# Two modulated layers: linear attention, experts, anchor attention, feed-forward network

A Trainium2 kernel in raw Bass, and a series of changes to it. Each change is traced through the code, then its result is given.

The kernel runs a setup once and then a body for each of the four batches: three trips of a `Fori` loop on each engine, and a last call with `more` false. Each engine has its own block; it counts its finished jobs on semaphores, and the others wait for a job through `now(job, b)` or `before(job, b)`. In the setup, weights go through `stage` and are split into a rounded part and a remainder, which `three` multiplies as three matmuls. Buffers such as `tmp`, `vout` and `ring` hold setup data first and working data later, and the eight banks of `ps` are shared by all stages, so counts such as `u_pe`, `u_dve`, `u_lo` and `u_act` order their reuse. In each batch a flag computed from the feed-forward weights' remainders selects, through `pe.If_eq(inexact, 0)`, whether the feed-forward matmuls include the product with the weight remainder.

## The inputs

The reference program's inputs, by name, type and shape:

~~~text
L0_attn_J: float32 [4, 1024, 128]
L0_attn_W_Q: float32 [128, 128]
L0_attn_W_K: float32 [128, 128]
L0_attn_gamma: float32 [128]
L0_attn_beta: float32 [128]
L0_ffn_gate_w: float32 [8, 128]
L0_ffn_gate_b: float32 [8]
L0_ffn_w1: float32 [8, 128, 512]
L0_ffn_b1: float32 [8, 512]
L0_ffn_w2: float32 [8, 512, 128]
L0_ffn_b2: float32 [8, 128]
L0_c: float32 [4, 128]
L0_wmod: float32 [128, 768]
L1_attn_W_emb: float32 [2048, 128]
L1_attn_W_anchor: float32 [64, 64]
L1_attn_W_out: float32 [128, 1024]
L1_attn_b_out: float32 [128]
L1_ffn_w1_w: float32 [512, 128]
L1_ffn_w1_s: float32 [512]
L1_ffn_w2_w: float32 [512, 128]
L1_ffn_w2_s: float32 [512]
L1_ffn_h1_w: float32 [512, 512]
L1_ffn_h1_s: float32 [512]
L1_ffn_h2_w: float32 [512, 512]
L1_ffn_h2_s: float32 [512]
L1_ffn_w3_w: float32 [128, 512]
L1_ffn_w3_s: float32 [128]
L1_c: float32 [4, 128]
L1_wmod: float32 [128, 768]
~~~

## The kernel

This version passes the check below. Parts that the changes do not touch are left out, as marked.

~~~python
from contextlib import ExitStack
import concourse.bass as bass
from concourse import mybir
ALU = mybir.AluOpType
ACT = mybir.ActivationFunctionType
F32 = mybir.dt.float32
F32R = mybir.dt.float32r
X = mybir.AxisListType.X
B, N, D = 4, 1024, 128
T = N // 128
G, GT = 2, 4
GW = GT * 128
E, HC = 8, 4
H, DH, A = 16, 64, 64
AC = H * A // 128
EPS = 1e-5
ACT_HI = (0, 2)
NC0, NC1 = 3, 5
NCOL = NC0 + NC1
C1B0, SB0, GB0, GA1, GABO, C1B1, SB1, GBS3 = range(NCOL)
R_C1A0, R_SA0, R_GG, R_GBETA, R_C1A1, R_SA1 = range(6)
TINY = 2.938737e-39
PREP_STEPS, MAIN_STEPS = 21, 94
# ... lines 24 to 28 left out
    def credit(self):
        return len(self.jobs) * self.by
    def now(self, job, b):
        return self.sem, ((b + 1) * len(self.jobs) + self.at[job] + 1) * self.by
    def before(self, job, b):
        return self.sem, (b * len(self.jobs) + self.at[job] + 1) * self.by
    def raise_(self, job):
        assert self.jobs[self.raised % len(self.jobs)] == job, (job, self.jobs[self.raised])
        self.raised += 1
        return self.sem, self.by
def build(nc, ins, out):
    ctx = ExitStack()
    with ctx:
        def sb(name, shape, dt=F32):
            return ctx.enter_context(nc.sbuf_tensor(name, shape, dt))
        def sem(name):
            return ctx.enter_context(nc.semaphore(name))
# ... lines 46 to 108 left out
        ps = ctx.enter_context(nc.psum_tensor("ps", [128, 8, 512], F32))
        scratch = nc.dram_tensor("rows_by_batch", (B, 6 * 128), F32, kind="Internal").ap()
        def f(ap):
            return ap.bitcast(F32)
# ... lines 113 to 195 left out
        EMB = 5632
        block = ctx.enter_context(nc.Block())
        def by_tile(ap):
            return ap.rearrange("(p t) d -> p t d", t=T)
        @block.sync
        def _(sp):
# ... lines 202 to 208 left out
            sp.dma_start(cmat[0:B, 1, :], ins["beta"].partition_broadcast(B)).then_inc(l_ln, 16)
            sp.dma_start(wm[:, 768:1536], ins["wmod"][:, 768:1536]).then_inc(l_mod1, 16)
            for dst, src in [(vout[:, 0:128], ins["W_K"]), (vout[:, 128:256], ins["W_Q"]),
                             (vout[:, 256:256 + E], ins["gate_w"]), (nmax[:, 0:1], ins["b_out"]),
# ... lines 213 to 228 left out
            sp.dma_start(xb[64:128, :, :], ins["w_out"][:, 8:16, :]).then_inc(l_emb, 16)
            sp.wait_ge(u_dve, 1)
            sp.dma_start(by_row[:, 4:6, :], rows[0:B, 4:6, :]).then_inc(l_scr1, 16)
            sp.dma_start(misc[64:128, :, :].rearrange("p a (h d) -> p (a h) d", d=128), ins["w_out"][:, 0:8, :])\
                .then_inc(l_emb, 16)
            sp.wait_ge(l_scr1, 16)
            sp.dma_start(rows[:, 4:6, :], first[4:6].partition_broadcast(128)).then_inc(l_rows1, 16)
            sp.wait_ge(u_lo, 4)
            sp.dma_start(stage[:, EMB:EMB + 2048], ins["w_emb"]).then_inc(l_emb, 16)
            sp.dma_start(stage[0:64, EMB + 2048:EMB + 2048 + A], ins["w_anchor"]).then_inc(l_emb, 16)
# ... lines 239 to 255 left out
        def _(pool):
            gp = nc.gpsimd
            oh = tmp[0:32, :, :].rearrange("p a n -> p (a n)")
            gp.memset(ident[:, :], 0.0).then_inc(u_pool, 1)
            gp.memset(oh, 0.0).then_inc(u_pool, 1)
            gp.memset(ones[:, :], 1.0).then_inc(u_pool, 1)
            gp.memset(neghalf[:, :], -0.5).then_inc(u_pool, 1)
            for e in range(E):
                gp.memset(order[:, e:e + 1], float(E - e)).then_inc(u_pool, 1)
            pool.wait_ge(u_pool, 12)
            gp.affine_select(out=ident[:, :], in_=ident[:, :], compare_op=ALU.not_equal, fill=1.0, base=0,
                             pattern=[[-1, 128]], channel_multiplier=1).then_inc(u_pool, 1)
            for base in (0, -H):
                v = oh.rearrange("p (h a) -> p h a", h=H)
                gp.affine_select(out=v, in_=v, compare_op=ALU.not_equal, fill=1.0, base=base,
                                 pattern=[[-1, H], [0, A]], channel_multiplier=1).then_inc(u_pool, 1)
                pool.wait_ge(u_pool, 14 if base == 0 else 15)
            def rstd(k, n, b):
                pool.wait_ge(*var[k].now(k, b))
                gp.tensor_tensor(rs[:, 0:n], ve[:, 0:n], neghalf[:, 0:n], ALU.pow).then_inc(*root[k].raise_(k))
# ... lines 276 to 291 left out
            def prepare_2(b):
                rstd("L0i", T, b)
                pool.wait_ge(*norm["L0i"].now("L0i", b))
                gp.tensor_tensor(hn[:, :, :], hn[:, :, :], rows[:, R_GG, :].unsqueeze(1).broadcast_to([128, T, 128]),
                                 ALU.mult).then_inc(*pool_x.raise_("gamma"))
                pool.wait_ge(*pool_x.now("gamma", b))
                gp.tensor_tensor(xa[:, :, :], xa[:, :, :], hn[:, :, :], ALU.add).then_inc(*pool_x.raise_("x"))
                rstd("L0b", T, b)
            def batch(b, more):
                acc = hn[:, GT:T, :].rearrange("p t d -> p (t d)")
                for n in ns:
                    if n % E:
                        pool.wait_ge(*dve_gated.now(n, b))
                        if n % E > 1:
                            pool.wait_ge(*pool_acc.now(n - 1, b))
                        gp.tensor_tensor(acc, acc, tmp[:, n % 2, :], ALU.add).then_inc(*pool_acc.raise_(n))
                    if n == 10:
                        rstd(("L1a", 0), GT, b)
# ... lines 310 to 331 left out
            pool.wait_ge(u_hi, 7)
            gp.tensor_tensor(w[:, 1, :], stage[:, at:at + n], f(w[:, 0, :]), ALU.subtract).then_inc(u_lo, 1)
            pool.wait_ge(l_rows1, 16)
            with pool.Fori(0, B - 1) as b:
# ... lines 336 to 338 left out
        def _(act):
            sc = nc.scalar
            def copy(dst, src, scale=1.0):
                return sc.activation(dst, src, ACT.Copy, scale=scale)
            act.wait_ge(l_mod, 32)
            sc.activation(lsum[:, 0:8].rearrange("p (l b) -> p l b", l=2), cols[:, :].rearrange("p (l b) -> p l b", l=2), ACT.Silu)\
                .then_inc(u_act, 1)
            def expert_hi(q):
                act.wait_ge(l_moe[q], 16)
                w, o = (w1, q) if q < 2 else (w2, q - 2)
                copy(w[:, 0, o * 2048:(o + 1) * 2048], stage[:, q * 2048:(q + 1) * 2048]).then_inc(u_hi, 1)
            expert_hi(0)
            expert_hi(1)
            def col(j):
                return cols[:, j:j + 1]
            def load_table(func):
                sc.activation(unused[:, :], ones[:, :], func)
            def from_psum(bank, dst, ev, job, func=ACT.Copy, **kw):
                sc.activation(dst, ps[:, bank, :], func, **kw).then_inc(*ev.raise_(job))
# ... lines 358 to 366 left out
            def prepare_1b(b):
                act.wait_ge(*pe_prep.now("gram", b))
                copy(gs[:, :], ps[:, 6, 0:128]).then_inc(*act_prep.raise_("gram"))
            def prepare_2(b):
                act.wait_ge(*act_gb.before(1, b))
                load_cols(0, b)
                act.wait_ge(*dve_hT.before(("ffn", 1), b))
                for g in gs2:
                    act.wait_ge(*pe_prep.now(("h1T", g), b))
                    from_psum(g, misc[:, g, :], act_prep, ("h1T", g), ACT.Identity, scale=col(C1B0), bias=col(SB0))
            def gates(step, g, b):
                if step == "th":
                    act.wait_ge(*dve_gap.now(g, b))
                    sc.activation(th[:, :], gap[:, :], ACT.Tanh, scale=0.5).then_inc(*act_gate.raise_(("th", g)))
                else:
                    act.wait_ge(*pe_gate.now(("wT", g), b))
                    copy(wT[:, g, :], ps[0:32, 1, :]).then_inc(*act_gate.raise_(("wT", g)))
            def attnT_out(t, b):
                if t == 0:
                    act.wait_ge(*pe_out.now(2 * E - 1, b))
                for h in range(2):
                    act.wait_ge(*pe_attnT.now((t, h), b))
                    copy(attnT[:, 4 * h:4 * h + 4, t * 128:(t + 1) * 128],
                         ps[:, h, :].rearrange("p (k n) -> p k n", k=4)).then_inc(*act_attnT.raise_((t, h)))
            def hidden(g, part, b):
                def rounded_product(c):
# ... lines 393 to 418 left out
            def out_y(g, b):
                act.wait_ge(*pe_ffn.now((g, "y"), b))
                from_psum(7, tmp[:, g, :], act_y, ("F", g), ACT.Copy, scale=col(GBS3))
            def batch(b, more):
# ... lines 423 to 483 left out
                for g in gs2:
                    act.wait_ge(*pe_fin.now(("O", g), b))
                    from_psum(2 + g, tmp[:, g, :], act_y, ("A", g), ACT.Identity, scale=col(GA1), bias=col(GABO))
                    if g:
                        act.wait_ge(*pe_res.now(("h3T", 0), b))
                        act.wait_ge(*pe_fin.now("s", b))
                        from_psum(0, misc[:, 0, :], act_h3T, 0, ACT.Identity, scale=col(C1B1), bias=col(SB1))
                if more:
                    prepare_1(b + 1)
# ... lines 493 to 495 left out
                act.wait_ge(*pe_res.now(("h3T", 1), b))
                from_psum(0, misc[:, 1, :], act_h3T, 1, ACT.Identity, scale=col(C1B1), bias=col(SB1))
                load_table(ACT.Gelu)
                hidden(0, "h1", b)
# ... lines 500 to 505 left out
                if more:
                    prepare_2(b + 1)
                hidden(1, "h2", b)
                if more:
                    gates("th", 0, b + 1)
                out_y(1, b)
            def spread(n, b):
                act.wait_ge(*pe_wb.now(n, b))
                act.wait_ge(*(dve_gated.now(n - 2, b) if n >= 2 else dve_hT.now(("moe", n), b)))
                from_psum(0, misc[:, n % 2, :], act_wb, n)
            prepare_1(0)
            expert_hi(2)
            prepare_1b(0)
            expert_hi(3)
            act.wait_ge(u_pe, 4)
            act.wait_ge(u_dve, 2)
            copy(tmp[:, :, :], ps[:, 6:8, :], scale=DH ** -0.5).then_inc(u_act, 1)
            act.wait_ge(u_act, 2)
            copy(anch[:, 0, :], tmp[:, :, :].rearrange("p a n -> p (a n)")).then_inc(u_act, 1)
            act.wait_ge(l_l1, 16)
            for w, at, n in L1_PARTS:
                copy(w[:, 0, :], stage[:, at:at + n]).then_inc(u_hi, 1)
            act.wait_ge(u_pe, 5)
            copy(vout[:, :], ps[:, 2:6, :].rearrange("p a n -> p (a n)")).then_inc(u_act, 1)
            prepare_2(0)
            gates("th", 0, 0)
            act.wait_ge(u_lo, 9)
            with act.Fori(0, B - 1) as b:
                batch(b, True)
            batch(B - 1, False)
        @block.vector
        def _(dve):
            v = nc.vector
            flat = "p a n -> p (a n)"
            chain = [0]
            u_chain = sem("setup_chain")
            def link(ins_):
                chain[0] += 1
                ins_.then_inc(u_chain, 1)
                dve.wait_ge(u_chain, chain[0])
# ... lines 546 to 550 left out
            def settle_alone(own, ins_):
                settle(own, ins_)
                v.memset(pad[:, :], 0.0)
            def layer_norm_stats(own, k, srcs):
                n = len(srcs)
                for i, s in enumerate(srcs):
                    last = v.bn_stats(stats[:, i, :], s)
                settle_alone(own, last)
                for i in range(n):
                    last = v.bn_aggr(mv[:, i, :], stats[:, i, :])
                settle(own, last)
                v.tensor_scalar(ve[:, 0:n], mv[:, 0:n, 1], EPS, None, ALU.add).then_inc(*var[k].raise_(k))
            def layer_norm_apply(own, k, srcs, dst):
                dve.wait_ge(*root[k].now(k, own[1]))
                for i, s in enumerate(srcs):
                    last = v.tensor_scalar(dst[:, i, :], s, mv[:, i, 0:1], rs[:, i:i + 1],
                                           ALU.subtract, ALU.mult)
                last.then_inc(*norm[k].raise_(k))
            def layer_norm(own, k, srcs, dst):
                layer_norm_stats(own, k, srcs)
                layer_norm_apply(own, k, srcs, dst)
            def tiles(x, g):
                return [x[:, t, :] for t in range(g * GT, (g + 1) * GT)]
            def split(own, dst_hi, dst_lo, src, ev, job):
                settle(own, v.tensor_copy(dst_hi, src))
                v.tensor_tensor(dst_lo, src, f(dst_hi), ALU.subtract).then_inc(*ev.raise_(job))
            def prepare_1(b, part):
                own, x = (prep_step, b), tiles(xa, 0) + tiles(xa, 1)
# ... lines 579 to 584 left out
            def prepare_2(b):
                dve.wait_ge(*pe_prep.now("P", b))
                v.scalar_tensor_tensor(pmat[:, :], ps[:, 7, 0:128], D ** -0.5, ident[:, :], ALU.mult, ALU.add)\
                    .then_inc(*dve_p.raise_("P"))
            def prepare_3(b, part):
                own = (prep_step, b)
                jn = [ps[:, g, t * 128:(t + 1) * 128] for g in gs2 for t in range(GT)]
                if part == "stats":
                    for g in gs2:
                        dve.wait_ge(*pe_prep.now(("jn", g), b))
                    layer_norm_stats(own, "L0i", jn)
                    return
                layer_norm_apply(own, "L0i", jn, hn)
            def prepare_4(b, part):
                own, x = (prep_step, b), tiles(xa, 0) + tiles(xa, 1)
                if part == "stats":
                    dve.wait_ge(*pool_x.now("x", b))
                    layer_norm_stats(own, "L0b", x)
                else:
                    layer_norm_apply(own, "L0b", x, hn)
            def prepare_5(b):
                own = (prep_step, b)
                dve.wait_ge(*pe_ffn.before((1, "b", 3), b))
                for g in gs2:
                    dve.wait_ge(*act_prep.now(("h1T", g), b))
                    split(own, hT[:, 0, g, :], hT[:, 1, g, :], misc[:, g, :], dve_hT, ("moe", g))
            def gates(g, b, step):
                own = (step, b)
                def over_e(ap):
                    return ap.unsqueeze(2).broadcast_to([128, GT, E])
                dve.wait_ge(*pe_gate.now(("gate", g), b))
                settle_alone(own, v.tensor_tensor(gt[:, :, :], ps[:, 1, 0:GT * E].rearrange("p (t e) -> p t e", t=GT),
                                                  gateb[:, :].unsqueeze(1).broadcast_to([128, GT, E]), ALU.add))
                for t in range(GT):
                    last = v.max(top[:, t, :], gt[:, t, :])
                settle(own, last)
                if g:
                    dve.wait_ge(*act_gate.now(("th", 0), b))
                v.tensor_tensor(gap[:, :], top[:, :, 0], top[:, :, 1], ALU.subtract)\
                    .then_inc(*dve_gap.raise_(g))
                v.tensor_tensor(above[:, :, :], gt[:, :, :], over_e(top[:, :, 1]), ALU.is_gt)
                settle(own, v.tensor_tensor(equal[:, :, :], gt[:, :, :], over_e(top[:, :, 1]), ALU.is_equal))
                settle_alone(own, v.tensor_tensor(equal[:, :, :], equal[:, :, :],
                                                  order[:, :].unsqueeze(1).broadcast_to([128, GT, E]), ALU.mult))
                for t in range(GT):
                    last = v.max(tops[:, t, :], equal[:, t, :])
                settle(own, last)
                v.tensor_tensor(wa[:, 0, :], top[:, :, 0], top[:, :, 1], ALU.is_gt)
                settle(own, v.tensor_tensor(wa[:, 1, :], tops[:, :, 0], tops[:, :, 1], ALU.subtract))
                settle(own, v.tensor_tensor(wa[:, 0, :], wa[:, 0, :], wa[:, 1, :], ALU.mult))
                settle(own, v.tensor_tensor(wa[:, 0, :], wa[:, 0, :], tops[:, :, 1], ALU.add))
                settle(own, v.tensor_tensor(equal[:, :, :], equal[:, :, :], over_e(wa[:, 0, :]), ALU.is_ge))
                dve.wait_ge(*act_gate.now(("th", g), b))
                v.tensor_scalar(wa[:, 0, :], th[:, :], 0.5, 0.5, ALU.mult, ALU.add)
                settle(own, v.tensor_scalar(wa[:, 1, :], th[:, :], -0.5, 0.5, ALU.mult, ALU.add))
                v.tensor_tensor(above[:, :, :], above[:, :, :], over_e(wa[:, 0, :]), ALU.mult)
                settle(own, v.tensor_tensor(equal[:, :, :], equal[:, :, :], over_e(wa[:, 1, :]), ALU.mult))
                settle(own, v.tensor_tensor(above[:, :, :], above[:, :, :], equal[:, :, :], ALU.add))
                if g:
                    dve.wait_ge(*pe_gate.now(("wT", 0), b))
                for r in range(2):
                    last = v.tensor_copy(w32[:, :, 0:8, r], above[:, :, :])
                settle(own, last)
                for r in range(2):
                    last = v.tensor_tensor(w32[:, :, 8:16, r], above[:, :, :], f(w32[:, :, 0:8, r]), ALU.subtract)
                last.then_inc(*dve_w.raise_(g))
# ... lines 651 to 691 left out
            def hT_ffn(g, b):
                dve.wait_ge(*act_h3T.now(g, b))
                split((main_step, b), hT[:, 0, g, :], hT[:, 1, g, :], misc[:, g, :], dve_hT, ("ffn", g))
            def neg_max(t, b):
# ... lines 696 to 739 left out
            def batch(b, more):
# ... lines 741 to 773 left out
                v.tensor_scalar(srec[:, 0, :], ps[:, 5, 0:AC], TINY, None, ALU.is_ge)
                v.tensor_scalar(srec[:, 1, :], ps[:, 5, 0:AC], TINY, None, ALU.max).then_inc(*dve_srec.raise_("s"))
                dve.wait_ge(*dve_srec.now("s", b))
                settle(own, v.reciprocal(srec[:, 2, :], srec[:, 1, :]))
                settle(own, v.tensor_tensor(srec[:, 2, :], srec[:, 2, :], srec[:, 0, :], ALU.mult))
                for j in range(4):
                    dve.wait_ge(*pe_fin.now(("C", j), b))
                    src = ps[:, 2 + j, :].rearrange("p (k n) -> p k n", k=2)
                    for half in range(2):
                        p = slice(64 * half, 64 * half + 64)
                        last = v.tensor_tensor(cmat[p, 2 * j:2 * j + 2, :], src[p, :, half * 128:half * 128 + 128],
                                               srec[p, 2, 2 * j:2 * j + 2].unsqueeze(2).broadcast_to([64, 2, 128]),
                                               ALU.mult)
                    last.then_inc(*dve_c.raise_(j))
                if more:
                    prepare_1(b + 1, "apply")
                for i, (w, _, n) in enumerate(L1_PARTS):
                    last = v.tensor_reduce(rest[:, i:i + 1], f(w[:, 1, :]), X, ALU.max, apply_absolute_value=True)
                settle(own, last)
                v.tensor_reduce(rest[:, 0:1], rest[:, :], X, ALU.max).then_inc(*dve_flag.raise_("rest"))
                dve.wait_ge(*pe_flag.now("rest", b))
                settle(own, v.tensor_reduce(flag[:, :], ps[0:1, 0, 0:128], X, ALU.max))
                settle(own, v.tensor_scalar(flag[:, :], flag[:, :], 0.0, None, ALU.is_gt))
                v.tensor_copy(flag_i[:, :], flag[:, :]).then_inc(*dve_flag.raise_("flag"))
                residual_stats("A", 0, "L1b", xb, b)
                normalized(0, "L1b", b)
# ... lines 800 to 822 left out
                for ev in (prep_step, main_step):
                    assert ev.raised % len(ev.jobs) == 0, (ev.raised, len(ev.jobs))
            prepare_1(0, "stats")
            raw = misc[0:B, :, :].rearrange(flat)
            raw1 = xb[0:B, :, :].rearrange("p t d -> p (t d)")
            m = [raw[:, 0:768].rearrange("p (j d) -> p j d", j=6), raw1[:, 0:768].rearrange("p (j d) -> p j d", j=6)]
            def modulation(l):
                for j in range(2):
                    last = v.tensor_copy(m[l][:, 3 * j:3 * j + 3, :].rearrange("p j d -> p (j d)"),
                                         ps[0:B, 2 + 2 * l + j, 0:384])
                link(last)
                mj = m[l].rearrange("p (a j) d -> p j a d", a=2)
                v.tensor_scalar(mj[:, 1], mj[:, 1], 1.0, None, ALU.add)
                v.tensor_scalar(cmat[0:B, 2:4, :], mj[:, 2], 0.0, 2.0, ALU.is_ge, ALU.mult)
                link(v.scalar_tensor_tensor(cmat[0:B, 4:6, :], mj[:, 2], -1.0, mj[:, 2], ALU.mult, ALU.max))
                link(v.tensor_scalar(cmat[0:B, 4:6, :], cmat[0:B, 4:6, :], 0.25, None, ALU.max))
                link(v.scalar_tensor_tensor(mj[:, 2], cmat[0:B, 2:4, :], -1.0, cmat[0:B, 4:6, :], ALU.add, ALU.mult))
            dve.wait_ge(u_raw, 1)
            modulation(0)
            v.tensor_copy(rows[0:B, R_C1A0, :], m[0][:, 1, :])
            v.tensor_copy(rows[0:B, R_SA0, :], m[0][:, 0, :])
            dve.wait_ge(l_ln, 32)
            v.tensor_tensor(rows[0:B, R_GG, :], m[0][:, 2, :], cmat[0:B, 0, :], ALU.mult)
            v.tensor_tensor(rows[0:B, R_GBETA, :], m[0][:, 2, :], cmat[0:B, 1, :], ALU.mult).then_inc(u_rows0, 1)
            prepare_1(0, "apply")
            dve.wait_ge(u_pe, 1)
            modulation(1)
            v.tensor_copy(rows[0:B, R_C1A1, :], m[1][:, 1, :])
            v.tensor_copy(rows[0:B, R_SA1, :], m[1][:, 0, :]).then_inc(u_dve, 1)
            dve.wait_ge(l_small, 8 * 16)
            dve.wait_ge(u_pool, 15)
            v.tensor_copy(onehot[:, :], tmp[0:32, :, :].rearrange(flat))
            link(v.tensor_copy(gatew[:, 0, :], vout[:, 256:256 + E]))
            v.tensor_tensor(gatew[:, 1, :], vout[:, 256:256 + E], f(gatew[:, 0, :]), ALU.subtract)
            dve.wait_ge(u_pe, 2)
            v.tensor_copy(wwt[:, :], ps[:, 3, 0:128]).then_inc(u_wwt, 1)
            mt = modt[:, :].rearrange("p (b j) -> p b j", b=B)
            pt = ps[:, 2, 0:7 * B].rearrange("p (j b) -> p b j", b=B)
            dve.wait_ge(u_pe, 3)
            v.tensor_copy(mt[:, :, C1B0:GA1 + 1], pt[:, :, 0:4])
            v.tensor_scalar(mt[:, :, GABO], pt[:, :, 3], nmax[:, 0:1], None, ALU.mult)
            v.tensor_copy(mt[:, :, C1B1:SB1 + 1], pt[:, :, 4:6])
            v.tensor_scalar(mt[:, :, GBS3], pt[:, :, 6], fs[:, 4 * HC:4 * HC + 1], None, ALU.mult).then_inc(u_dve, 1)
            def expert_lo(q):
                dve.wait_ge(u_hi, q + 1)
                w, o = (w1, q) if q < 2 else (w2, q - 2)
                v.tensor_tensor(w[:, 1, o * 2048:(o + 1) * 2048], stage[:, q * 2048:(q + 1) * 2048],
                                f(w[:, 0, o * 2048:(o + 1) * 2048]), ALU.subtract).then_inc(u_lo, 1)
            def ffn_lo(i):
                w, at, n = L1_PARTS[i]
                dve.wait_ge(u_hi, 5 + i)
                v.tensor_tensor(w[:, 1, :], stage[:, at:at + n], f(w[:, 0, :]), ALU.subtract).then_inc(u_lo, 1)
            for q in range(3):
                expert_lo(q)
            prepare_2(0)
            expert_lo(3)
            prepare_3(0, "stats")
            prepare_3(0, "apply")
            prepare_4(0, "stats")
            dve.wait_ge(u_act, 3)
            v.tensor_tensor(anch[:, 1, :], tmp[:, :, :].rearrange(flat), f(anch[:, 0, :]), ALU.subtract)\
                .then_inc(u_lo, 1)
            prepare_4(0, "apply")
            for i in (0, 1, 3):
                ffn_lo(i)
            prepare_5(0)
            gates(0, 0, prep_step)
            dve.wait_ge(u_lo, 9)
            with dve.Fori(0, B - 1) as b:
                batch(b, True)
            batch(B - 1, False)
        @block.tensor
        def _(pe):
            te = nc.tensor
            def transposes(bank, srcs, ev, job, rows_=128):
                for i, s in enumerate(srcs):
                    last_ = te.transpose(ps[0:rows_, bank, i * 128:(i + 1) * 128], s, ident[:, :])
                last_.then_inc(*ev.raise_(job))
            def three(out_, w, x, first, last_, all_=True):
                te.matmul(out_, w(0), x(0), start=first, stop=False)
                if not all_:
                    return te.matmul(out_, w(0), x(1), start=False, stop=last_)
                te.matmul(out_, w(0), x(1), start=False, stop=False)
                return te.matmul(out_, w(1), x(0), start=False, stop=last_)
            def tiles(x, g):
                return [x[:, t, :] for t in range(g * GT, (g + 1) * GT)]
            def quarters(x):
                return [x[:, t * 128:(t + 1) * 128] for t in range(GT)]
            def prepare_1(b):
                for g in gs2:
                    pe.wait_ge(*pool_h.now(("L0", g), b))
                    pe.wait_ge(*dve_c.before(3, b))
                    transposes(4 + g, tiles(hn, g), pe_prep, ("h0T", g))
            def prepare_1b(b):
                pe.wait_ge(*act_z.before("z", b))
                for t in ts:
                    last = te.matmul(ps[:, 6, 0:128], hn[:, t, :], hn[:, t, :], start=t == 0, stop=t == T - 1)
                last.then_inc(*pe_prep.raise_("gram"))
            def prepare_2(b):
                pe.wait_ge(*act_prep.now("gram", b))
                te.matmul(ps[:, 7, 0:128], wwt[:, :], gs[:, :], start=True, stop=True).then_inc(*pe_prep.raise_("P"))
            def prepare_3(b):
                pe.wait_ge(*dve_p.now("P", b))
                for g in gs2:
                    pe.wait_ge(*act_prep.now(("h0T", g), b))
                    pe.wait_ge(*(dve_res.before(("A", 1), b) if g else act_h3T.before(1, b)))
                    for t in range(GT):
                        last = te.matmul(ps[:, g, t * 128:(t + 1) * 128], h0T[:, g, t * 128:(t + 1) * 128],
                                         pmat[:, :], start=True, stop=True)
                    last.then_inc(*pe_prep.raise_(("jn", g)))
            def prepare_4(b):
                pe.wait_ge(*norm["L0b"].now("L0b", b))
                for g in gs2:
                    transposes(g, tiles(hn, g), pe_prep, ("h1T", g))
            def gates(g, b):
                pe.wait_ge(*dve_hT.now(("moe", 1), b))
                if g:
                    pe.wait_ge(*act_gate.now(("wT", 0), b))
                for t in range(GT):
                    last = three(ps[:, 1, t * E:(t + 1) * E], lambda i: hT[:, i, g, t * 128:(t + 1) * 128],
                                 lambda i: gatew[:, i, :], True, True)
                last.then_inc(*pe_gate.raise_(("gate", g)))
# ... lines 945 to 948 left out
            def first_product(n, b):
                g, e = divmod(n, E)
                for c in cs:
# ... lines 952 to 954 left out
                    three(ps[:, 2 + mm % 4, :], lambda i: w1[:, i, at:at + 128], lambda i: hT[:, i, g, :],
                          True, True).then_inc(*pe_hid.raise_(mm))
            def spread_gates(n, b):
                g, e = divmod(n, E)
# ... lines 959 to 974 left out
            def logits(t, b):
# ... lines 976 to 978 left out
                for h in range(2):
                    last_ = three(ps[:, 2 + 2 * (t % 2) + h, :], lambda i: hT[:, i, t // GT, tok],
                                  lambda i: anch[:, i, h * 512:(h + 1) * 512], True, True)
                last_.then_inc(*pe_logits.raise_(t))
            def max_transposed(t, b):
# ... lines 984 to 990 left out
                if t >= 3:
                    pe.wait_ge(*act_attnT.now((t - 3, 1), b))
                transposes(1, [f(m32[:, :])], pe_maxT, t, 32)
            def shift(t, b):
                pe.wait_ge(*act_maxT.now(t, b))
                for h in range(2):
                    last_ = te.matmul(ps[:, 2 + 2 * (t % 2) + h, :], mTs, onehot[:, h * 512:(h + 1) * 512],
                                      start=False, stop=True, skip_group_check=True)
                last_.then_inc(*pe_shift.raise_(t))
            def gather(t, b):
                pe.wait_ge(*dve_attn.now(t, b))
                for h in range(2):
                    last_ = te.matmul(ps[:, 6 + h, :], hn[:, t, :], ring[:, 2 * (t % 2) + h, :],
                                      start=t == 0, stop=t == T - 1)
                last_.then_inc(*pe_z.raise_(t))
            def attn_transposed(t, b):
                for h in range(2):
                    if t:
                        pe.wait_ge(*act_attnT.now((t - 1, h), b))
                    elif h == 0:
                        pe.wait_ge(*act_wb.now(2 * E - 1, b))
                    if h == 1 and t + 2 < T:
                        pe.wait_ge(*act_maxT.now(t + 2, b))
                    transposes(h, quarters(ring[:, 2 * (t % 2) + h, :]), pe_attnT, (t, h))
            def outputs(g, ks, b):
                for k in ks:
                    if g == 0 and k % 2 == 0:
                        pe.wait_ge(*dve_c.now(k // 2, b))
                    last_ = te.matmul(ps[:, 2 + g, :], cmat[:, k, :], attnT[:, k, g * GW:(g + 1) * GW],
                                      start=k == 0, stop=k == AC - 1)
                if k == AC - 1:
                    last_.then_inc(*pe_fin.raise_(("O", g)))
            def residual_transposed(p, g, bank, b):
                pe.wait_ge(*act_y.now((p, g), b))
                if p == "F":
                    if g:
                        pe.wait_ge(*dve_res.now(("F", 0), b))
                else:
                    pe.wait_ge(*(dve_res.now(("A", 0), b) if g else dve_srec.now("s", b)))
                transposes(bank, quarters(tmp[:, g, :]), pe_res, (p, g))
            def h3_transposed(g, b):
                pe.wait_ge(*norm[("L1b", g)].now(("L1b", g), b))
                pe.wait_ge(*(act_h3T.now(0, b) if g else dve_flag.now("flag", b)))
                transposes(0, quarters(misc[:, g, :]), pe_res, ("h3T", g))
            def bank_read(g, m_, b):
                if m_ < 4:
                    return act_ffn.now((0, "h2", m_), b) if g else act_y.now(("A", 1), b)
                m_ -= 4
                if m_ >= 8:
                    return act_ffn.now((g, "h1", m_ - 8), b)
                return dve_prod.now((g, m_ // 2), b) if m_ % 2 else act_ffn.now((g, "ab", m_ // 2), b)
            def first_layer(g, b, all_):
                pe.wait_ge(*dve_hT.now(("ffn", g), b))
                for c in cs:
                    for k in range(2):
                        m_ = 2 * c + k
                        pe.wait_ge(*bank_read(g, m_, b))
                        at = (k * HC + c) * 128
                        three(ps[:, 2 + m_ % 4, :], lambda i: fab[:, i, at:at + 128], lambda i: hT[:, i, g, :],
                              True, True, all_).then_inc(*pe_ffn.raise_((g, "ab"[k], c)))
            def hidden_layer(g, part, w, src, src_set, base, b, all_):
                for pair in range(2):
                    for kc in cs:
                        pe.wait_ge(*dve_split.now((g, src, kc), b))
                        for o in (2 * pair, 2 * pair + 1):
                            if kc == 0:
                                pe.wait_ge(*bank_read(g, base + o, b))
                            at = kc * 512 + o * 128
                            last_ = three(ps[:, 2 + (base + o) % 4, :], lambda i: w[:, i, at:at + 128],
                                          lambda i: hid[:, src_set, kc, i, :], kc == 0, kc == HC - 1, all_)
                            if kc == HC - 1:
                                last_.then_inc(*pe_ffn.raise_((g, part, o)))
            def last_layer(g, src_set, b, all_):
                if g:
                    pe.wait_ge(*dve_res.now(("F", 0), b))
                for kc in cs:
                    pe.wait_ge(*dve_split.now((g, "h2", kc), b))
                    last_ = three(ps[:, 7, :], lambda i: fy[:, i, kc * 128:(kc + 1) * 128],
                                  lambda i: hid[:, src_set, kc, i, :], kc == 0, kc == HC - 1, all_)
                last_.then_inc(*pe_ffn.raise_((g, "y")))
            def ffn(b, more, all_):
                if more:
                    pe.wait_ge(*act_prep.now(("h0T", 1), b + 1))
                first_layer(0, b, all_)
                h3_transposed(1, b)
                if more:
                    prepare_2(b + 1)
                hidden_layer(0, "h1", fh1, "ab", 0, 8, b, all_)
                if more:
                    prepare_3(b + 1)
                hidden_layer(0, "h2", fh2, "h1", 1, 12, b, all_)
                first_layer(1, b, all_)
                last_layer(0, 0, b, all_)
                hidden_layer(1, "h1", fh1, "ab", 1, 8, b, all_)
                residual_transposed("F", 0, 7, b)
                if more:
                    prepare_4(b + 1)
                hidden_layer(1, "h2", fh2, "h1", 0, 12, b, all_)
                if more:
                    gates(0, b + 1)
                last_layer(1, 1, b, all_)
                residual_transposed("F", 1, 7, b)
            def batch(b, more):
                acc = hn[:, GT:T, :].rearrange("p t d -> p (t d)")
                for n in ns:
                    if n == 3:
                        gates(1, b)
                    first_product(n, b)
                    if n == 0:
                        gates_transposed(0, b)
                    if n == 5:
                        gates_transposed(1, b)
                    if n > 1:
# ... lines 1104 to 1119 left out
                for t in range(T + 2):
# ... lines 1121 to 1125 left out
                        max_transposed(t, b)
                    if t >= 2:
                        attn_transposed(t - 2, b)
                    if 2 <= t + 1 < T:
                        logits(t + 1, b)
                    if t < T:
                        shift(t, b)
                    if t == 1:
                        pe.wait_ge(*act_gb.now(1, b))
                        transposes(1, quarters(acc), pe_res, ("M", 1))
                    if t == 2:
                        pe.wait_ge(*pool_h.now(("L1", 1), b))
                        pe.wait_ge(*act_attnT.now((0, 1), b))
                        transposes(1, tiles(hn, 1), pe_res, ("h2T", 1))
                pe.wait_ge(*pool_asum.now(T - 1, b))
                asum = misc[:, :, :].rearrange("p a n -> p (a n)")
                for k in range(AC):
                    last = te.matmul(ps[:, 5, k:k + 1], asum[:, k * 128:(k + 1) * 128], ones[:, :], start=True, stop=True)
                last.then_inc(*pe_fin.raise_("s"))
                pe.wait_ge(*act_z.now("z", b))
                zT = ring[:, 0:2, :].rearrange("p a n -> p (a n)")
                for j in range(4):
                    if j == 3:
                        pe.wait_ge(*dve_srec.now("s", b))
                    for k in range(2):
                        q = 2 * j + k
                        last = te.matmul(ps[:, 2 + j, k * 256:(k + 1) * 256], zT[:, q * 128:(q + 1) * 128],
                                         vout[:, q * 256:(q + 1) * 256], start=True, stop=True)
                    last.then_inc(*pe_fin.raise_(("C", j)))
                pe.wait_ge(*act_attnT.now((T - 1, 1), b))
                outputs(0, range(AC), b)
                outputs(1, range(AC // 2), b)
                pe.wait_ge(*dve_flag.now("rest", b))
                te.transpose(ps[0:1, 0, 0:128], rest[:, 0:1], ident[:, :]).then_inc(*pe_flag.raise_("rest"))
                residual_transposed("A", 0, 1, b)
                outputs(1, range(AC // 2, AC), b)
                if more:
                    prepare_1(b + 1)
                residual_transposed("A", 1, 1, b)
                h3_transposed(0, b)
                if more:
                    prepare_1b(b + 1)
                pe.reg_load(inexact, flag_i[0:1, 0:1])
                before = {ev: ev.raised for ev in every}
                with pe.If_eq(inexact, 0):
                    ffn(b, more, False)
                for ev, n in before.items():
                    ev.raised = n
                with pe.Else():
                    ffn(b, more, True)
            pe.wait_ge(u_act, 1)
            wm = ring[:, 0:3, :].rearrange("p a n -> p (a n)")
            for l in range(2):
                if l:
                    pe.wait_ge(l_mod1, 16)
                for j in range(2):
                    last = te.matmul(ps[0:B, 2 + 2 * l + j, 0:384], lsum[:, 4 * l:4 * l + 4],
                                     wm[:, 768 * l + 384 * j:768 * l + 384 * (j + 1)], start=True, stop=True)
                last.then_inc(u_pe if l else u_raw, 1)
            pe.wait_ge(u_dve, 1)
            pe.wait_ge(l_small, 8 * 16)
            te.matmul(ps[:, 3, 0:128], vout[:, 0:128], vout[:, 128:256], start=True, stop=True).then_inc(u_pe, 1)
            pe.wait_ge(u_pool, 13)
            m0 = misc[0:B, :, :].rearrange("p a n -> p (a n)")
            m1 = xb[0:B, :, :].rearrange("p t d -> p (t d)")
            for j, (src, at) in enumerate([(m0, 4), (m0, 3), (m0, 5), (m1, 2), (m1, 4), (m1, 3), (m1, 5)]):
                last = te.transpose(ps[:, 2, j * B:(j + 1) * B], src[:, at * 128:(at + 1) * 128], ident[0:B, 0:B])
            last.then_inc(u_pe, 1)
            prepare_1(0)
            prepare_1b(0)
            pe.wait_ge(u_wwt, 1)
            prepare_2(0)
            prepare_3(0)
            pe.wait_ge(l_emb, 4 * 16)
            pe.wait_ge(u_dve, 2)
            for g in gs2:
                pe.wait_ge(*act_prep.now(("h0T", g), 0))
            pe.wait_ge(u_lo, 4)
            w_a = stage[0:64, EMB + 2048:EMB + 2048 + A]
            for h in range(H):
                last = te.matmul(ps[:, 6 + h // 8, (h % 8) * A:(h % 8 + 1) * A],
                                 stage[0:64, EMB + h * 128:EMB + (h + 1) * 128], w_a, start=True, stop=True)
            last.then_inc(u_pe, 1)
            for h in range(H):
                w_o = misc[64:128, h // 4, (h % 4) * 128:(h % 4 + 1) * 128] if h < 8 else xb[64:128, h % 8, :]
                last = te.matmul(ps[:, 2 + h // 4, (h % 4) * 128:(h % 4 + 1) * 128],
                                 stage[64:128, EMB + h * 128:EMB + (h + 1) * 128], w_o, start=True, stop=True)
            last.then_inc(u_pe, 1)
            prepare_4(0)
            gates(0, 0)
            pe.wait_ge(u_act, 4)
            pe.wait_ge(u_lo, 9)
            inexact = pe.alloc_register("inexact")
            with pe.Fori(0, B - 1) as b:
                batch(b, True)
            batch(B - 1, False)
def kernel(**inputs):
    import numpy as np
    import concourse.bacc as bacc
    from concourse.bass_utils import run_bass_kernel_spmd
    i = {k: np.asarray(v) for k, v in inputs.items()}
    def c(a):
        return np.ascontiguousarray(a)
    def out_chunks(w, k):
        o, n = w.shape
        return w.T.reshape(k, 128, o).transpose(1, 0, 2).reshape(128, k * o)
    emb = i["L1_attn_W_emb"]
# ... lines 1233 to 1254 left out
    aps = {k: nc.dram_tensor(f"in_{k}", a.shape, mybir.dt.from_np(a.dtype), kind="ExternalInput").ap()
           for k, a in arrays.items()}
    out = nc.dram_tensor("out_x", (B, N, D), F32, kind="ExternalOutput").ap()
# ... lines 1258 to 1261 left out
~~~

## The check

Each version is built for the chip and then run in the instruction-level simulator with its race detector on. The run must end, and the outputs must be finite and agree with the reference within bounds. A version can fail by a data race (a PSUM bank conflict among them), a semaphore race, a deadlock, NaN or inf, wrong values, a read of memory that it has not written, or a refusal by the build. The simulator fills memory that was never written with NaN and refuses most reads of bytes that still belong to an earlier tile.

## Change 1, to the kernel above

~~~diff
--- before.py
+++ after.py
@@ -518,7 +518,6 @@
             prepare_1b(0)
             expert_hi(3)
             act.wait_ge(u_pe, 4)
-            act.wait_ge(u_dve, 2)
             copy(tmp[:, :, :], ps[:, 6:8, :], scale=DH ** -0.5).then_inc(u_act, 1)
             act.wait_ge(u_act, 2)
             copy(anch[:, 0, :], tmp[:, :, :].rearrange("p a n -> p (a n)")).then_inc(u_act, 1)
@@ -527,6 +526,7 @@
                 copy(w[:, 0, :], stage[:, at:at + n]).then_inc(u_hi, 1)
             act.wait_ge(u_pe, 5)
             copy(vout[:, :], ps[:, 2:6, :].rearrange("p a n -> p (a n)")).then_inc(u_act, 1)
+            act.wait_ge(u_dve, 2)
             prepare_2(0)
             gates("th", 0, 0)
             act.wait_ge(u_lo, 9)
@@ -850,10 +850,6 @@
             v.tensor_copy(rows[0:B, R_C1A1, :], m[1][:, 1, :])
             v.tensor_copy(rows[0:B, R_SA1, :], m[1][:, 0, :]).then_inc(u_dve, 1)
             dve.wait_ge(l_small, 8 * 16)
-            dve.wait_ge(u_pool, 15)
-            v.tensor_copy(onehot[:, :], tmp[0:32, :, :].rearrange(flat))
-            link(v.tensor_copy(gatew[:, 0, :], vout[:, 256:256 + E]))
-            v.tensor_tensor(gatew[:, 1, :], vout[:, 256:256 + E], f(gatew[:, 0, :]), ALU.subtract)
             dve.wait_ge(u_pe, 2)
             v.tensor_copy(wwt[:, :], ps[:, 3, 0:128]).then_inc(u_wwt, 1)
             mt = modt[:, :].rearrange("p (b j) -> p b j", b=B)
@@ -876,15 +872,20 @@
                 expert_lo(q)
             prepare_2(0)
             expert_lo(3)
+            dve.wait_ge(u_pool, 15)
+            link(v.tensor_copy(onehot[:, :], tmp[0:32, :, :].rearrange(flat)))
+            link(v.tensor_copy(gatew[:, 0, :], vout[:, 256:256 + E]))
+            link(v.tensor_tensor(gatew[:, 1, :], vout[:, 256:256 + E], f(gatew[:, 0, :]), ALU.subtract))
             prepare_3(0, "stats")
             prepare_3(0, "apply")
-            prepare_4(0, "stats")
             dve.wait_ge(u_act, 3)
             v.tensor_tensor(anch[:, 1, :], tmp[:, :, :].rearrange(flat), f(anch[:, 0, :]), ALU.subtract)\
                 .then_inc(u_lo, 1)
+            ffn_lo(0)
+            prepare_4(0, "stats")
+            ffn_lo(1)
             prepare_4(0, "apply")
-            for i in (0, 1, 3):
-                ffn_lo(i)
+            ffn_lo(3)
             prepare_5(0)
             gates(0, 0, prep_step)
             dve.wait_ge(u_lo, 9)
@@ -1165,6 +1166,7 @@
                 h3_transposed(0, b)
                 if more:
                     prepare_1b(b + 1)
+                pe.wait_ge(*dve_flag.now("flag", b))
                 pe.reg_load(inexact, flag_i[0:1, 0:1])
                 before = {ev: ev.raised for ev in every}
                 with pe.If_eq(inexact, 0):
~~~

The vector engine fills `onehot` and `gatew` later, after `expert_lo(3)`, `ffn_lo` and the `anch` remainder are reordered, the scalar engine's `u_dve` wait moves down to `prepare_2(0)`, and the tensor engine gains a `dve_flag` wait. Two things are to be checked: whether the `onehot` read of `tmp` is ordered before the scalar engine overwrites `tmp`, and whether the `gatew` reads of `vout` precede its overwrite.

The `onehot` copy reads `tmp[0:32, :, :]` and now stands directly behind `expert_lo(3)`. The scalar engine overwrites `tmp` with `copy(tmp[:, :, :], ps[:, 6:8, :], scale=DH ** -0.5)` behind `act.wait_ge(u_pe, 4)`. The tensor engine raises that fourth count after `pe.wait_ge(u_dve, 2)` and `pe.wait_ge(u_lo, 4)`. The second `u_dve` belongs to the `mt[:, :, GBS3]` write, ahead of every `expert_lo`. The first four `u_lo` counts are the four `expert_lo`: the `anch` remainder waits for `u_act` 3 and `ffn_lo(0)` for `u_hi` 5, both raised after the copy into `tmp`. The chain covers the vector engine through `expert_lo(3)` and stops one instruction short of the `onehot` copy. The write of `tmp` and that read are unordered, which is a data race.

The `gatew` instructions read `vout` after that. The scalar engine overwrites `vout` behind `act.wait_ge(u_pe, 5)`, and between counts 4 and 5 the tensor engine only issues sixteen more matmuls. These accesses are unordered too. The `tmp` fault is met first, because it comes earlier on both queues.

Verdict: it fails with a data race.

Result: the version failed with a data race.

~~~text
RaceCondition: Single-core race (core 0)
WRITE(tmp) without proper synchronization with prior op READ(tmp) which is DVE instruction #57, but this WRITE is only synchronized with DVE instructions through #56.
Prior Instruction I-2244 : DVE TensorCopy wait:S[consts_made]>=15 out=[dt.float32r@onehot_set:[[1024, 32], [1, 1024]]] in=[dt.float32@tmp_set:[[1024, 32], [1, 1024]]]  update:S[setup_chain]++1
Current Instruction I-559 : ACT Activation wait:S[pe_setup]>=4 out=[dt.float32@tmp_set:[[1024, 128], [1, 1024]]] in=[dt.float32@ps_set+3072:[[4096, 128], [1, 1024]], 0, 0.125, 0] func=ActivationFunctionType.Copy  update:S[act_setup]++1
~~~

## Change 2, to the kernel above

~~~diff
--- before.py
+++ after.py
@@ -1145,18 +1145,14 @@
                 pe.wait_ge(*act_z.now("z", b))
                 zT = ring[:, 0:2, :].rearrange("p a n -> p (a n)")
                 for j in range(4):
-                    if j == 3:
-                        pe.wait_ge(*dve_srec.now("s", b))
                     for k in range(2):
                         q = 2 * j + k
                         last = te.matmul(ps[:, 2 + j, k * 256:(k + 1) * 256], zT[:, q * 128:(q + 1) * 128],
                                          vout[:, q * 256:(q + 1) * 256], start=True, stop=True)
                     last.then_inc(*pe_fin.raise_(("C", j)))
-                pe.wait_ge(*act_attnT.now((T - 1, 1), b))
+                pe.wait_ge(*dve_c.now(3, b))
                 outputs(0, range(AC), b)
                 outputs(1, range(AC // 2), b)
-                pe.wait_ge(*dve_flag.now("rest", b))
-                te.transpose(ps[0:1, 0, 0:128], rest[:, 0:1], ident[:, :]).then_inc(*pe_flag.raise_("rest"))
                 residual_transposed("A", 0, 1, b)
                 outputs(1, range(AC // 2, AC), b)
                 if more:
@@ -1176,12 +1172,10 @@
             pe.wait_ge(u_act, 1)
             wm = ring[:, 0:3, :].rearrange("p a n -> p (a n)")
             for l in range(2):
-                if l:
-                    pe.wait_ge(l_mod1, 16)
                 for j in range(2):
                     last = te.matmul(ps[0:B, 2 + 2 * l + j, 0:384], lsum[:, 4 * l:4 * l + 4],
                                      wm[:, 768 * l + 384 * j:768 * l + 384 * (j + 1)], start=True, stop=True)
-                last.then_inc(u_pe if l else u_raw, 1)
+            last.then_inc(u_pe, 1)
             pe.wait_ge(u_dve, 1)
             pe.wait_ge(l_small, 8 * 16)
             te.matmul(ps[:, 3, 0:128], vout[:, 0:128], vout[:, 128:256], start=True, stop=True).then_inc(u_pe, 1)
@@ -1213,8 +1207,10 @@
             last.then_inc(u_pe, 1)
             prepare_4(0)
             gates(0, 0)
-            pe.wait_ge(u_act, 4)
-            pe.wait_ge(u_lo, 9)
+            pe.wait_ge(u_act, 3)
+            pe.wait_ge(u_dve, 4)
+            te.transpose(ps[0:1, 7, 0:128], rest[:, 0:1], ident[:, :]).then_inc(u_pe, 1)
+            pe.wait_ge(u_dve, 5)
             inexact = pe.alloc_register("inexact")
             with pe.Fori(0, B - 1) as b:
                 batch(b, True)
~~~

On the tensor engine, several waits and the `u_raw` increment go, a `dve_c` wait replaces the `act_attnT` wait ahead of `outputs`, and the `rest` transpose moves from `batch` into setup between new `u_dve` waits. Two things are to be checked: whether `u_raw` is still raised for the vector engine's wait before `modulation(0)`, and whether `u_dve` reaches the 4 and 5 that the tensor engine awaits.

`last.then_inc(u_pe if l else u_raw, 1)` raised `u_raw` in pass `l = 0`. Its replacement `last.then_inc(u_pe, 1)` follows the loop and raises `u_pe` alone, while `dve.wait_ge(u_raw, 1)` stays ahead of `modulation(0)`. The vector engine is left standing there.

The `u_dve` increments on the `R_SA1` copy and the `mt[:, :, GBS3]` write make 2, against waits for 4 and 5, and both stand behind the `u_raw` wait. That is a second stall.

An earlier fault lies in the same loop. The matmuls of pass `l = 1` read `wm` from column 768 on, a part of `ring`. `sp.dma_start(wm[:, 768:1536], ins["wmod"][:, 768:1536])` fills it and counts 16 on `l_mod1`. The diff deletes `pe.wait_ge(l_mod1, 16)`. Ahead of these matmuls only `pe.wait_ge(u_act, 1)` is left, and the scalar instruction behind it waited for `l_mod`, another count. The Trainium skill's page "DMA: Bandwidth & Descriptors" states that only the full 16 means the data has landed. The read of `ring` is unordered against the load, a race among the tensor engine's first four matmuls, before any stall is found.

Verdict: it fails with a data race.

Result: the version failed with a data race.

~~~text
RaceCondition: Single-core race (core 0)
READ(ring) without proper synchronization with prior op WRITE(ring) that updates mod1_loaded to 16, but this READ only waited on mod1_loaded >= 0. The prior op is SDMA packets on HWDGE queue of SP (qSPDynamicHW) engines 0,1,2,3,4,5,6,7,8,9,10,11,12,13,14,15 (#5 on engine 0).
Prior Instruction I-117 :  SP DMACopy out=[dt.float32@ring_set+768:[[2048, 128], [1, 768]]] in=[dt.float32@in_wmod_set+768:[[1536, 128], [1, 768]]] queue=qSPDynamicHW mode=Copy oob_is_err=True cce_op=AluOpType.bypass single_packet=False ant_dge_precooked=True  update:S[mod1_loaded]+=16
[cut]
~~~

## Change 3, to the kernel above

~~~diff
--- before.py
+++ after.py
@@ -878,13 +878,14 @@
             expert_lo(3)
             prepare_3(0, "stats")
             prepare_3(0, "apply")
-            prepare_4(0, "stats")
             dve.wait_ge(u_act, 3)
             v.tensor_tensor(anch[:, 1, :], tmp[:, :, :].rearrange(flat), f(anch[:, 0, :]), ALU.subtract)\
                 .then_inc(u_lo, 1)
+            ffn_lo(0)
+            prepare_4(0, "stats")
+            ffn_lo(1)
             prepare_4(0, "apply")
-            for i in (0, 1, 3):
-                ffn_lo(i)
+            ffn_lo(3)
             prepare_5(0)
             gates(0, 0, prep_step)
             dve.wait_ge(u_lo, 9)
@@ -1014,8 +1015,6 @@
                     transposes(h, quarters(ring[:, 2 * (t % 2) + h, :]), pe_attnT, (t, h))
             def outputs(g, ks, b):
                 for k in ks:
-                    if g == 0 and k % 2 == 0:
-                        pe.wait_ge(*dve_c.now(k // 2, b))
                     last_ = te.matmul(ps[:, 2 + g, :], cmat[:, k, :], attnT[:, k, g * GW:(g + 1) * GW],
                                       start=k == 0, stop=k == AC - 1)
                 if k == AC - 1:
@@ -1030,7 +1029,7 @@
                 transposes(bank, quarters(tmp[:, g, :]), pe_res, (p, g))
             def h3_transposed(g, b):
                 pe.wait_ge(*norm[("L1b", g)].now(("L1b", g), b))
-                pe.wait_ge(*(act_h3T.now(0, b) if g else dve_flag.now("flag", b)))
+                pe.wait_ge(*(act_h3T.now(0, b) if g else act_attnT.now((T - 1, 0), b)))
                 transposes(0, quarters(misc[:, g, :]), pe_res, ("h3T", g))
             def bank_read(g, m_, b):
                 if m_ < 4:
@@ -1082,9 +1081,9 @@
                 first_layer(1, b, all_)
                 last_layer(0, 0, b, all_)
                 hidden_layer(1, "h1", fh1, "ab", 1, 8, b, all_)
+                if more:
+                    prepare_4(b + 1)
                 residual_transposed("F", 0, 7, b)
-                if more:
-                    prepare_4(b + 1)
                 hidden_layer(1, "h2", fh2, "h1", 0, 12, b, all_)
                 if more:
                     gates(0, b + 1)
@@ -1138,15 +1137,14 @@
                         pe.wait_ge(*act_attnT.now((0, 1), b))
                         transposes(1, tiles(hn, 1), pe_res, ("h2T", 1))
                 pe.wait_ge(*pool_asum.now(T - 1, b))
+                pe.wait_ge(*act_attnT.now((T - 1, 1), b))
                 asum = misc[:, :, :].rearrange("p a n -> p (a n)")
                 for k in range(AC):
-                    last = te.matmul(ps[:, 5, k:k + 1], asum[:, k * 128:(k + 1) * 128], ones[:, :], start=True, stop=True)
+                    last = te.matmul(ps[:, 1, k:k + 1], asum[:, k * 128:(k + 1) * 128], ones[:, :], start=True, stop=True)
                 last.then_inc(*pe_fin.raise_("s"))
                 pe.wait_ge(*act_z.now("z", b))
                 zT = ring[:, 0:2, :].rearrange("p a n -> p (a n)")
                 for j in range(4):
-                    if j == 3:
-                        pe.wait_ge(*dve_srec.now("s", b))
                     for k in range(2):
                         q = 2 * j + k
                         last = te.matmul(ps[:, 2 + j, k * 256:(k + 1) * 256], zT[:, q * 128:(q + 1) * 128],
@@ -1165,6 +1163,7 @@
                 h3_transposed(0, b)
                 if more:
                     prepare_1b(b + 1)
+                pe.wait_ge(*dve_flag.now("flag", b))
                 pe.reg_load(inexact, flag_i[0:1, 0:1])
                 before = {ev: ev.raised for ev in every}
                 with pe.If_eq(inexact, 0):
~~~

The column sums of `asum` go to bank 1 of `ps`, several tensor-engine waits are removed or replaced, `prepare_4` precedes `residual_transposed`, and vector setup work is reordered. Two things are to be checked: whether the vector engine computes `srec` from the bank that holds those sums, and whether each `cmat` read in `outputs` is ordered after the vector engine's write.

The two `v.tensor_scalar` instructions that fill `srec[:, 0, :]` and `srec[:, 1, :]` still read `ps[:, 5, 0:AC]`, eight columns of bank 5, while the sums now go to `ps[:, 1, k:k + 1]`. Bank 5 is also the output `ps[:, 2 + j, ...]` of `j = 3`. In the kernel above, `pe.wait_ge(*dve_srec.now("s", b))` held `j = 3` until the second of these reads had raised `dve_srec`, so the vector engine's own waits ahead of the reads cannot cover `("C", 3)`. The diff deletes that wait. Ahead of `j = 3` stand `pool_asum`, `act_attnT` and `act_z`, and none of these counts is raised behind the `srec` reads. The matmuls write bank 5 while nothing orders them against the reads. The Trainium skill's page "PSUM — Partial Sum Buffer" makes two engines on one bank and quadrant a collision, and both accesses span 128 partitions.

`outputs` loses `pe.wait_ge(*dve_c.now(k // 2, b))`, so its `cmat[:, k, :]` reads ahead of `pe.wait_ge(*dve_flag.now("rest", b))` are unordered against the vector engine's writes. Bank 5 is met first: `j = 3` precedes `outputs` on one queue, and the `srec` reads precede the `cmat` writes on the other.

Verdict: it fails with a data race.

Result: the version failed with a data race.

~~~text
PsumBankConflict: PSUM bank conflict (core 0): DVE READ(ps) and the earlier PE WRITE(ps) both use PSUM bank 5, partitions 0-31, and nothing orders them: the earlier instruction is PE instruction #693 and engine DVE is only synchronized with PE instructions through #685. Two engines may not access one 2048-byte PSUM bank within the same 32-partition quadrant at the same time, reads included and whether or not their bytes overlap (here partitions 0-127 on PE and 0-127 on DVE): the bank is one single-ported RAM per partition and the hardware does not arbitrate. On trn2 the NEFF runs to completion and NRT reports TRAINIUM_NC_ERROR_TYPE_PSUM_COLLISION (NRT_EXEC_COMPLETED_WITH_ERR, code 1004), a colliding read can return corrupted data and a colliding Activation or DVE write is mostly dropped; measured for every pairing of a PE write, an Activation read or write and a DVE read or write in one block, clean across quadrants and across banks. Order the two with a semaphore wait, or put them on different banks. (neuron-cc's scheduler fences such pairs, in a pass concourse does not run; Tile serializes the accesses to each PSUM bank.)
[cut]
~~~

## Change 4, to the kernel above

~~~diff
--- before.py
+++ after.py
@@ -518,7 +518,6 @@
             prepare_1b(0)
             expert_hi(3)
             act.wait_ge(u_pe, 4)
-            act.wait_ge(u_dve, 2)
             copy(tmp[:, :, :], ps[:, 6:8, :], scale=DH ** -0.5).then_inc(u_act, 1)
             act.wait_ge(u_act, 2)
             copy(anch[:, 0, :], tmp[:, :, :].rearrange("p a n -> p (a n)")).then_inc(u_act, 1)
@@ -850,10 +849,6 @@
             v.tensor_copy(rows[0:B, R_C1A1, :], m[1][:, 1, :])
             v.tensor_copy(rows[0:B, R_SA1, :], m[1][:, 0, :]).then_inc(u_dve, 1)
             dve.wait_ge(l_small, 8 * 16)
-            dve.wait_ge(u_pool, 15)
-            v.tensor_copy(onehot[:, :], tmp[0:32, :, :].rearrange(flat))
-            link(v.tensor_copy(gatew[:, 0, :], vout[:, 256:256 + E]))
-            v.tensor_tensor(gatew[:, 1, :], vout[:, 256:256 + E], f(gatew[:, 0, :]), ALU.subtract)
             dve.wait_ge(u_pe, 2)
             v.tensor_copy(wwt[:, :], ps[:, 3, 0:128]).then_inc(u_wwt, 1)
             mt = modt[:, :].rearrange("p (b j) -> p b j", b=B)
@@ -876,15 +871,20 @@
                 expert_lo(q)
             prepare_2(0)
             expert_lo(3)
+            dve.wait_ge(u_pool, 15)
+            link(v.tensor_copy(onehot[:, :], tmp[0:32, :, :].rearrange(flat)))
+            link(v.tensor_copy(gatew[:, 0, :], vout[:, 256:256 + E]))
+            link(v.tensor_tensor(gatew[:, 1, :], vout[:, 256:256 + E], f(gatew[:, 0, :]), ALU.subtract))
             prepare_3(0, "stats")
             prepare_3(0, "apply")
-            prepare_4(0, "stats")
             dve.wait_ge(u_act, 3)
             v.tensor_tensor(anch[:, 1, :], tmp[:, :, :].rearrange(flat), f(anch[:, 0, :]), ALU.subtract)\
                 .then_inc(u_lo, 1)
+            ffn_lo(0)
+            prepare_4(0, "stats")
+            ffn_lo(1)
             prepare_4(0, "apply")
-            for i in (0, 1, 3):
-                ffn_lo(i)
+            ffn_lo(3)
             prepare_5(0)
             gates(0, 0, prep_step)
             dve.wait_ge(u_lo, 9)
@@ -1165,6 +1165,7 @@
                 h3_transposed(0, b)
                 if more:
                     prepare_1b(b + 1)
+                pe.wait_ge(*dve_flag.now("flag", b))
                 pe.reg_load(inexact, flag_i[0:1, 0:1])
                 before = {ev: ev.raised for ev in every}
                 with pe.If_eq(inexact, 0):
~~~

The scalar engine's `u_dve` wait is removed, the vector engine fills `onehot` and `gatew` after `expert_lo(3)`, its `anch` and `ffn_lo` steps are reordered, and the tensor engine gains a `dve_flag` wait. Two things are to be checked: whether the `gatew` reads of `vout` are ordered before `vout` is overwritten, and whether the `onehot` read of `tmp` is ordered before the scalar engine's copy into `tmp`.

The two `gatew` instructions read `vout[:, 256:256 + E]` and now follow `expert_lo(3)` and the `onehot` copy. The scalar engine overwrites all of `vout` behind `act.wait_ge(u_pe, 5)`. The tensor engine raises that count after sixteen matmuls that follow count 4, with no wait between. Count 4 stands behind `pe.wait_ge(u_dve, 2)` and `pe.wait_ge(u_lo, 4)`. The `mt[:, :, GBS3]` write raises `u_dve` to 2, and the four `expert_lo` raise `u_lo` to 4, all ahead of the `gatew` instructions. The overwrite of `vout` is unordered against them.

The `onehot` copy reads `tmp[0:32, :, :]` right after `expert_lo(3)`. The scalar engine's copy of banks 6 and 7 into `tmp` waits for `u_pe` 4 alone. The later `u_lo` raisers cannot supply the count of 4 early: the `anch` remainder needs `u_act` 3 and `ffn_lo(0)` needs `u_hi` 5, and both counts come after the copy into `tmp`. That copy is therefore ordered behind `expert_lo(3)` and not behind the next instruction, the read of `tmp`. This data race is met before the one on `vout`, since the scalar engine writes `tmp` first and the vector engine reads it first.

Verdict: it fails with a data race.

Result: the version failed with a data race.

~~~text
RaceCondition: Single-core race (core 0)
WRITE(tmp) without proper synchronization with prior op READ(tmp) which is DVE instruction #57, but this WRITE is only synchronized with DVE instructions through #56.
Prior Instruction I-2243 : DVE TensorCopy wait:S[consts_made]>=15 out=[dt.float32r@onehot_set:[[1024, 32], [1, 1024]]] in=[dt.float32@tmp_set:[[1024, 32], [1, 1024]]]  update:S[setup_chain]++1
Current Instruction I-559 : ACT Activation wait:S[pe_setup]>=4 out=[dt.float32@tmp_set:[[1024, 128], [1, 1024]]] in=[dt.float32@ps_set+3072:[[4096, 128], [1, 1024]], 0, 0.125, 0] func=ActivationFunctionType.Copy  update:S[act_setup]++1
~~~

## Change 5, to the kernel above

~~~diff
--- before.py
+++ after.py
@@ -878,13 +878,14 @@
             expert_lo(3)
             prepare_3(0, "stats")
             prepare_3(0, "apply")
-            prepare_4(0, "stats")
             dve.wait_ge(u_act, 3)
             v.tensor_tensor(anch[:, 1, :], tmp[:, :, :].rearrange(flat), f(anch[:, 0, :]), ALU.subtract)\
                 .then_inc(u_lo, 1)
+            ffn_lo(0)
+            prepare_4(0, "stats")
+            ffn_lo(1)
             prepare_4(0, "apply")
-            for i in (0, 1, 3):
-                ffn_lo(i)
+            ffn_lo(3)
             prepare_5(0)
             gates(0, 0, prep_step)
             dve.wait_ge(u_lo, 9)
@@ -1165,6 +1166,7 @@
                 h3_transposed(0, b)
                 if more:
                     prepare_1b(b + 1)
+                pe.wait_ge(*dve_flag.now("flag", b))
                 pe.reg_load(inexact, flag_i[0:1, 0:1])
                 before = {ev: ev.raised for ev in every}
                 with pe.If_eq(inexact, 0):
~~~

The vector engine's setup computes the `anch` remainder and `ffn_lo(0)` before `prepare_4(0, "stats")` and `ffn_lo(1)` after it, and the tensor engine waits on `dve_flag` before loading `inexact`. Two things are to be checked: whether `u_act` 3 and `u_hi` 5 are reached without anything that needs `prepare_4(0, "stats")`, and whether the `dve_flag` wait is met in every batch.

The scalar engine raises `u_act` with the Silu, the copy into `tmp`, the `anch` copy and the `vout` copy, so 3 is the `anch` copy. It stands behind `u_pe` 4 and `u_dve` 2. The tensor engine reaches `u_pe` 4 after `prepare_3(0)`, `u_dve` 2 and `u_lo` 4, which the vector engine feeds with `prepare_2(0)`, the `mt[:, :, GBS3]` write and four `expert_lo`, all ahead of the moved lines. The four `expert_hi` raise `u_hi` to 4, and the first `L1_PARTS` copy makes 5, behind the load count `l_l1`. `prepare_4(0, "stats")` feeds `var["L0b"]`, then the pool's `rstd("L0b", T, b)`, the tensor engine's `prepare_4(0)` and the scalar engine's `prepare_2(0)`. The last two stand after `u_pe` 4 and after the `L1_PARTS` copies, so no circle closes. `ffn_lo` takes no `settle` step, and the `prep_step` order is unchanged.

The vector engine raises `dve_flag` `"flag"` with the `flag_i` copy in every batch. `h3_transposed(0, b)`, just ahead on the tensor engine, already waits for `dve_flag.now("flag", b)`, the same count. The new wait is met when it is reached.

Verdict: it passes the check.

Result: the version passed the check.

## Change 6, on top of change 5

~~~diff
--- before.py
+++ after.py
@@ -518,7 +518,6 @@
             prepare_1b(0)
             expert_hi(3)
             act.wait_ge(u_pe, 4)
-            act.wait_ge(u_dve, 2)
             copy(tmp[:, :, :], ps[:, 6:8, :], scale=DH ** -0.5).then_inc(u_act, 1)
             act.wait_ge(u_act, 2)
             copy(anch[:, 0, :], tmp[:, :, :].rearrange("p a n -> p (a n)")).then_inc(u_act, 1)
~~~

The scalar engine no longer waits for `u_dve` 2 before it copies banks 6 and 7 of `ps` into `tmp`. Two things are to be checked: whether the wait for `u_pe` 4 alone orders the vector engine's `onehot` read of `tmp` before that copy, and whether the `modt` writes are still ordered before `load_cols` in `prepare_2(0)`.

The tensor engine raises `u_pe` to 4 with the last of the sixteen `w_a` matmuls, issued after `pe.wait_ge(u_dve, 2)` and `pe.wait_ge(u_lo, 4)`. On the vector engine `u_dve` becomes 2 with the `mt[:, :, GBS3]` write. The `onehot` copy out of `tmp` stands well before it, with `link(v.tensor_copy(gatew[:, 0, :], ...))` between them, which waits for its own completion. The Trainium skill's page "PSUM — Partial Sum Buffer" states that the vector engine's queue is strict FIFO and that an increment on an engine instruction fires at its completion. So `u_dve` 2 covers the `onehot` read, and `u_pe` 4 carries that order on to the scalar engine's copy into `tmp`.

The four `modt` writes fill `mt` from `C1B0` through `GBS3`, and the last of them raises `u_dve` to 2. The scalar engine reaches `prepare_2(0)`, and `load_cols` in it, after `act.wait_ge(u_pe, 4)` and `act.wait_ge(u_pe, 5)`. Count 4 includes the tensor engine's wait for `u_dve` 2, so all four writes come before `load_cols`. The removed wait asked for a count already implied.

Verdict: it passes the check.

Result: the version passed the check.
